# A change to a kernel

A Trainium2 kernel in Tile. Each change is traced through the code before it is run; then its result is given, and at the end why.

## The inputs

From the reference program:

~~~python
kernel_name = 'mk_seq_preln_d1_jaxref_r4_9ed6d1'
_drawn_inputs = setup_inputs
def setup_inputs(seed: int=0):
    np.random.seed(seed)
    _w = jnp.asarray
    def _L0_attn_setup():
        import jax, jax.numpy as jnp
        import numpy as np
        DIM = 256
        HEADS = 16
        DIM_HEAD = 64
        DIM_INNER = HEADS * DIM_HEAD
        def rms_norm(x, gamma):
            eps = 1e-12
            norm = jnp.maximum(jnp.linalg.norm(x, axis=-1, keepdims=True), eps)
            return x / norm * x.shape[-1] ** 0.5 * (gamma + 1.0)
        key = jax.random.key(seed)
        k1, k2, k3 = jax.random.split(key, 3)
        x = jax.random.normal(k1, (2, 512, DIM), dtype=jnp.float32)
        gamma = jnp.zeros((DIM,), dtype=jnp.float32)
        w_qkv = jax.random.normal(k2, (DIM, DIM_INNER * 3), dtype=jnp.float32) * DIM ** (-0.5)
        w_out = jax.random.normal(k3, (DIM_INNER, DIM), dtype=jnp.float32) * DIM_INNER ** (-0.5)
        return {'x': x, 'gamma': gamma, 'w_qkv': w_qkv, 'w_out': w_out}
    _L0_attn_in = _L0_attn_setup()
    def _L0_ffn_setup():
        import jax, jax.numpy as jnp
        import numpy as np
        NUM_EXPERTS = 8
        TOP_K = 2
        key = jax.random.key(seed)
        ks = jax.random.split(key, 4)
        B, S, H, F = (4, 1024, 256, 1024)
        x = jax.random.normal(ks[0], (B, S, H), dtype=jnp.float32)
        router_w = jax.random.normal(ks[1], (H, NUM_EXPERTS), dtype=jnp.float32) * 0.02
        w1 = jax.random.normal(ks[2], (H, F), dtype=jnp.float32) * 0.02
        b1 = jnp.zeros((F,), dtype=jnp.float32)
        w2 = jax.random.normal(ks[3], (F, H), dtype=jnp.float32) * 0.02
        b2 = jnp.zeros((H,), dtype=jnp.float32)
        return {'x': x, 'router_w': router_w, 'w1': w1, 'b1': b1, 'w2': w2, 'b2': b2}
    _L0_ffn_in = _L0_ffn_setup()
    _d = {'L0_attn_x': _L0_attn_in['x'], 'L0_attn_gamma': _L0_attn_in['gamma'], 'L0_attn_w_qkv': _L0_attn_in['w_qkv'], 'L0_attn_w_out': _L0_attn_in['w_out'], 'L0_ffn_router_w': _L0_ffn_in['router_w'], 'L0_ffn_w1': _L0_ffn_in['w1'], 'L0_ffn_b1': _L0_ffn_in['b1'], 'L0_ffn_w2': _L0_ffn_in['w2'], 'L0_ffn_b2': _L0_ffn_in['b2']}
    _x0 = _d['L0_attn_x']
    _d['L0_attn_x'] = jax.random.normal(jax.random.fold_in(jax.random.key(seed), 1), (8, 512, 256), dtype=_x0.dtype)
    del _x0
    return _d
def setup_inputs(seed=0):
    import zlib
    import numpy as np
    out = dict(_drawn_inputs(seed))
    spreads = {'L0_attn_gamma': (0.0, 0.416), 'L0_ffn_b1': (0.0, 0.1), 'L0_ffn_b2': (0.0, 0.1)}
    factors = {'L0_ffn_router_w': 8.0}
    for name, (base, spread) in spreads.items():
        noise = np.random.default_rng([zlib.crc32(name.encode()), seed]).standard_normal(out[name].shape)
        drawn = base * np.exp(spread * noise) if base else spread * noise
        out[name] = jnp.asarray(drawn.astype(out[name].dtype))
    for name, factor in factors.items():
        out[name] = (out[name] * factor).astype(out[name].dtype)
    return out
~~~

## The kernel

This version passes the check below.

~~~python
from contextlib import ExitStack
from math import log
import concourse.bass as bass
import concourse.tile as tile
from concourse import mybir
from concourse.bass import ts
from concourse.masks import make_identity
from concourse._compat import with_exitstack
F32 = mybir.dt.float32
F32R = mybir.dt.float32r
F16 = mybir.dt.float16
U32 = mybir.dt.uint32
AF = mybir.ActivationFunctionType
ALU = mybir.AluOpType
AX = mybir.AxisListType
PSUM = bass.MemoryType.PSUM
DRAM = bass.MemoryType.DRAM
HEADS = 16
DH = 64
LN_EPS = 1e-5
NORM_EPS = 1e-12
P = 128
LAG = 4
RING = 2
VW = 130
WARM = 40
EARLY = 3
XB = 3
class Ordered:
    def __init__(self, tc, engine, on=False):
        self.tc, self.engine, self.on, self.last = tc, engine, on, None
    def __getattr__(self, name):
        method = getattr(self.engine, name)
        def issue(*args, **kw):
            i = method(*args, **kw)
            if self.on:
                if self.last is not None:
                    self.tc.add_manual_dep(
                        i.ins, self.last.name,
                        mybir.DependencyInfo(
                            mybir.DependencyClass.NoSync, mybir.DependencyReason.DATA
                        ),
                        reason="order",
                    )
            self.last = i.ins
            return i
        return issue
class Core:
    def __init__(self, tc):
        nc = tc.nc
        self.tensor = Ordered(tc, nc.tensor, True)
        self.vector, self.scalar = Ordered(tc, nc.vector), Ordered(tc, nc.scalar)
        self.gpsimd, self.sync = Ordered(tc, nc.gpsimd), Ordered(tc, nc.sync)
    def keep_order(self, on):
        for e in (self.vector, self.scalar, self.gpsimd, self.sync):
            e.on = on
@with_exitstack
def preln_block(
    ctx: ExitStack,
    tc: tile.TileContext,
    x: bass.AP,
    gamma: bass.AP,
    w_qkv: bass.AP,
    w_out: bass.AP,
    router_w: bass.AP,
    w1: bass.AP,
    b1: bass.AP,
    w2: bass.AP,
    b2: bass.AP,
    out: bass.AP,
):
    nc = Core(tc)
    nc.keep_order(True)
    B, S, D = x.shape
    INNER = HEADS * DH
    NE = router_w.shape[1]
    NF = w1.shape[1] // P
    NT = S // P
    NC = D // P
    NP = HEADS // 2
    NTA = B * NT
    const = ctx.enter_context(tc.tile_pool(name="const", bufs=1))
    stat = ctx.enter_context(tc.tile_pool(name="stat", bufs=1))
    tiny = ctx.enter_context(tc.tile_pool(name="tiny", bufs=3))
    stage = ctx.enter_context(tc.tile_pool(name="stage", bufs=6))
    dram = ctx.enter_context(tc.tile_pool(name="dram", bufs=1, space=DRAM))
    xr = x.rearrange("b (t p) d -> b p t d", p=P)
    outr = out.rearrange("b (t p) d -> b p t d", p=P)
    xs = {}
    def load_x(b, queues=(nc.sync,)):
        xs[b] = const.tile([P, NT, D], F32, tag="x", name=f"x{b}", bufs=XB)
        for i, q in enumerate(queues):
            rows = ts(i, NT // len(queues))
            q.dma_start(out=xs[b][:, rows, :], in_=xr[b][:, rows, :])
    def staged(name, src, eng, shape=(NC, 512)):
        t = stage.tile([P, *shape], F32, tag="stage", name=name)
        eng.dma_start(out=t, in_=src)
        return t
    wqkv_r = w_qkv.rearrange("(c p) f -> p c f", p=P)
    load_x(0, (nc.sync, nc.scalar))
    gam = const.tile([P, NC], F32, name="gam")
    nc.sync.dma_start(out=gam, in_=gamma.rearrange("(c p) -> p c", p=P))
    raw = {}
    for name, off, eng in (
        ("q0", 0, nc.scalar), ("k0", INNER, nc.sync), ("v0", 2 * INNER, nc.sync),
        ("v1", 2 * INNER + 512, nc.sync), ("q1", 512, nc.sync), ("k1", INNER + 512, nc.sync),
    ):
        raw[name] = staged(f"w_{name}", wqkv_r[:, :, off : off + 512], eng)
    for b in range(1, XB):
        load_x(b)
    w_r = const.tile([P, NC, NE], F32, name="w_r")
    b_1 = const.tile([P, NF], F32, name="b_1")
    b_2 = const.tile([P, D], F32, name="b_2")
    def load_small():
        nc.sync.dma_start(out=w_r, in_=router_w.rearrange("(c p) e -> p c e", p=P))
        nc.sync.dma_start(out=b_1, in_=b1.rearrange("(c p) -> p c", p=P))
        nc.sync.dma_start(out=b_2, in_=b2.partition_broadcast(P))
    ident = const.tile([P, P], F32, name="ident")
    make_identity(tc.nc, ident)
    halves = const.tile([P, 2, NT], F32, name="halves")
    nc.vector.memset(halves[:, 0, :], -0.5)
    nc.vector.memset(halves[:, 1, :], 0.5)
    ones = const.tile([P, P], F32R, name="ones")
    nc.vector.memset(ones.bitcast(F32), 1.0)
    gam1 = const.tile([P, NC], F32, name="gam1")
    first = const.tile([P, 1], F32, name="first")
    nc.scalar.activation(first, ones[:, 0:1].bitcast(F32), AF.Exp)
    wqk = [const.tile([P, NC, 2, INNER], F32R, tag=f"big{i}", name=f"wqk{i}") for i in range(2)]
    wr = const.tile([P, NC, 2 * NE], F32R, name="wr")
    def split(hi, lo, src, eng):
        nc.scalar.copy(hi, src)
        return lambda: eng.tensor_tensor(lo, src, hi.bitcast(F32), ALU.subtract)
    def part_qk(n, half, c):
        hi, lo = (w[:, c, "qk".index(n), ts(half, 512)] for w in wqk)
        return hi, lo, raw[f"{n}{half}"][:, c]
    x2d = [dram.tile([P, NT, D], F32, tag=f"x2_{b}", name=f"x2_{b}") for b in range(B)]
    yTd = [dram.tile([P, NC, 2, S], F32, tag=f"yT_{b}", name=f"yT_{b}") for b in range(B)]
    comb = stat.tile([P, B, NT], F32, name="comb")
    with ExitStack() as att:
        work = att.enter_context(tc.tile_pool(name="work", bufs=1))
        e_p = att.enter_context(tc.tile_pool(name="e", bufs=3))
        hl_p = att.enter_context(tc.tile_pool(name="hl", bufs=4))
        o_p = att.enter_context(tc.tile_pool(name="o", bufs=2))
        ps_s = att.enter_context(tc.tile_pool(name="ps_s", bufs=2, space=PSUM))
        ps_o = att.enter_context(tc.tile_pool(name="ps_o", bufs=1, space=PSUM))
        ps_m = att.enter_context(tc.tile_pool(name="ps_m", bufs=3, space=PSUM))
        QK = [
            [work.tile([P, 2, S], F32R, tag=f"{n}{r}", name=f"{n}{r}") for n in ("QT", "KT")]
            for r in range(RING)
        ]
        VT = [work.tile([P, HEADS, VW], F16, tag=f"VT{r}", name=f"VT{r}") for r in range(NT)]
        wv = [work.tile([P, NC, INNER], F32R, tag=f"wv{i}", name=f"wv{i}") for i in range(2)]
        wo = [work.tile([P, NP, D], F32R, tag=f"wo{i}", name=f"wo{i}") for i in range(2)]
        xnT, O, OT, po, hT = {}, {}, {}, {}, {}
        made = {}
        def done(*what):
            made[what] = made.get(what, 0) + 1
        def need(n, *what):
            assert made.get(what, 0) == n, (what, made.get(what))
        def bank(name):
            return ps_m.tile([P, S], F32, tag="pm", name=name)
        scales, wsq = {}, {}
        def square_wv(c, j):
            if j not in wsq:
                wsq[j] = stage.tile([P, NC, 512], F32R, tag="stage", name=f"wsq{j}")
            nc.scalar.activation(
                wsq[j][:, c, :], raw[f"v{j}"][:, c, :], AF.Square, scale=gam1[:, c : c + 1]
            )
        def sum_wv(j):
            pn = bank(f"pn{j}")
            for i in range(4):
                for c in range(NC):
                    nc.tensor.matmul(
                        pn[:, 2 * i : 2 * i + 2], wsq[j][:, c, ts(i, P)], ones[:, 0:2],
                        start=(c == 0 and i == 0), stop=(c == NC - 1), skip_group_check=True,
                    )
            return None, lambda: find_scales(j, pn[:, 0:8].rearrange("p (i two) -> p i two", two=2))
        def find_scales(j, pn):
            v = nc.vector
            n2 = stat.tile([P, 4], F32, name=f"n2_{j}")
            v.tensor_scalar(n2, pn[:, :, 0], 1e-30, 1e36, ALU.max, ALU.min)
            u = stat.tile([P, 4], U32, name=f"u_{j}")
            v.tensor_scalar(u, n2.bitcast(U32), 23, None, ALU.logical_shift_right)
            v.tensor_scalar(u, u, 3, None, ALU.add)
            v.tensor_scalar(u, u, 1, None, ALU.logical_shift_right)
            s = stat.tile([P, 4], U32, name=f"s_{j}")
            v.tensor_scalar(s, u, -1, 202, ALU.mult, ALU.add)
            si = stat.tile([P, 4], U32, name=f"si_{j}")
            v.tensor_scalar(si, u, 52, None, ALU.add)
            v.tensor_scalar(s, s, 23, None, ALU.logical_shift_left)
            v.tensor_scalar(si, si, 23, None, ALU.logical_shift_left)
            scales[j] = s.bitcast(F32), si.bitcast(F32)
        diag = {}
        def place_scales(j):
            diag[j] = stage.tile([P, 4, P], F32R, tag="stage", name=f"dg{j}")
            for i in range(4):
                nc.scalar.activation(
                    diag[j][:, i, :], ident, AF.Copy, scale=scales[j][0][:, i : i + 1]
                )
        def spread_scales(j):
            ps = bank(f"ps{j}")
            for i in range(4):
                nc.tensor.matmul(ps[:, ts(i, P)], ones, diag[j][:, i, :], start=True, stop=True)
            return None, lambda: [scale_wv(c, j, ps) for c in range(NC)]
        def scale_wv(c, j, ps):
            rv = raw[f"v{j}"][:, c, :]
            nc.vector.tensor_tensor(rv, rv, ps, ALU.mult)
            done("scaled", c, j)
        def split_qk1(n, c, eng):
            split(*part_qk(n, 1, c), eng)()
            done("wqk")
        def split_wv(c, j, eng):
            need(1, "scaled", c, j)
            cols = ts(j, 512)
            split(wv[0][:, c, cols], wv[1][:, c, cols], raw[f"v{j}"][:, c, :], eng)()
            done("wv", j)
        raw_o = {}
        def load_wo(j):
            wo_r = w_out.rearrange("(c p) d -> p c d", p=P)
            raw_o[j] = staged(f"w_o{j}", wo_r[:, ts(j, 4), :], nc.sync, (4, D))
        def split_wo(k):
            t = raw_o[k // 4][:, k % 4, :]
            nc.vector.tensor_scalar(t, t, scales[k // 4][1][:, k % 4 : k % 4 + 1], None, ALU.mult)
            split(wo[0][:, k, :], wo[1][:, k, :], t, nc.vector)()
            done("wo", k // 4)
        def split_wr():
            split(wr[:, :, 0:NE], wr[:, :, NE : 2 * NE], w_r, nc.vector)()
            done("wr")
        norm1, norm2 = {}, {}
        def new_norm(norm, b, tag):
            norm[b] = [tiny.tile([P, NT], F32, tag=f"{n}{tag}", name=n) for n in ("nm", "ssq")]
        def square(nm, ssq, xt, t):
            sq = e_p.tile([P, D], F32, tag="sq", name="sq", bufs=1)
            c = slice(t, t + 1)
            nc.scalar.activation(sq, xt[:, t, :], AF.Square, bias=nm[:, c], accum_out=ssq[:, c])
        def sums1(b, t):
            if b not in norm1:
                norm1[b] = [tiny.tile([P, NT, 2], F32, tag="mv", name="mv")]
            stats = tiny.tile([P, 6], F32, tag="stats", name="stats")
            nc.vector.bn_stats(stats, xs[b][:, t, :])
            nc.vector.bn_aggr(norm1[b][0][:, t, :], stats)
        def scale1(b):
            var = norm1[b][0][:, :, 1]
            t = tiny.tile([P, 2, NT], F32, tag="pow1", name="pow1")
            nc.vector.tensor_scalar_add(t[:, 0, :], var, LN_EPS)
            nc.vector.tensor_scalar(t[:, 1, :], var, float(D), 1e-30, ALU.mult, ALU.max)
            nc.gpsimd.tensor_tensor(t, t, halves, ALU.pow)
            norm1[b] += [None, t[:, 1, :], t[:, 0, :]]
        def scale1_rest(b):
            norm, rstd = norm1[b][2:]
            nc.vector.tensor_mul(norm, norm, rstd)
            nc.vector.tensor_scalar_max(norm, norm, NORM_EPS)
            nc.vector.reciprocal(norm, norm)
            nc.vector.scalar_tensor_tensor(norm, rstd, float(D) ** 0.5, norm, ALU.mult, ALU.mult)
        xn = {}
        def normalize(norm, b, t, tag):
            if t == 0:
                xn[tag, b] = work.tile([P, NT, D], F32, tag="xn", name=f"{tag}{b}")
            nm, _, sc = norm[b][:3]
            done("xn", tag, b)
            c = slice(t, t + 1)
            mean, op = (nm[:, t, 0:1], ALU.subtract) if tag == "x" else (nm[:, c], ALU.add)
            eng = nc.vector if (tag, b) == ("x", 0) else nc.gpsimd
            eng.tensor_scalar(
                xn[tag, b][:, t, :], xs[b][:, t, :], mean, sc[:, c], op, ALU.mult
            )
        def transpose_x(b, c):
            if c == 0:
                xnT[b] = work.tile([P, NC, 2, S], F32R, tag="xnT", bufs=2, name=f"xnT{b}")
            pt = bank("pt")
            need(NT, "xn", "x", b)
            for t in range(NT):
                nc.tensor.transpose(pt[:, ts(t, P)], xn["x", b][:, t, ts(c, P)], ident)
            g = gam1[:, c : c + 1]
            hi, lo = xnT[b][:, c, 0, :], xnT[b][:, c, 1, :]
            return (
                lambda: nc.scalar.activation(hi, pt, AF.Copy, scale=g),
                lambda: (
                    nc.vector.scalar_tensor_tensor(
                        lo, pt, g, hi.bitcast(F32), ALU.mult, ALU.subtract
                    ),
                    done("xnT", b),
                ),
            )
        PARTS = ((0, 0), (1, 0), (0, 1))
        def make_v(b, t, j):
            pm = bank("pv")
            need(NC, "xnT", b)
            need(NC, "wv", j)
            assert b == 0 or made.get(("pv", b - 1), 0) >= 16 * (j + 1)
            k = 0
            for c in range(NC):
                for i, m in PARTS:
                    nc.tensor.matmul(
                        pm, xnT[b][:, c, i, ts(t, P)], wv[m][:, c, ts(j, 512)],
                        start=(k == 0), stop=(k == 3 * NC - 1),
                    )
                    k += 1
            vt = VT[t][:, 8 * j : 8 * j + 8, :]
            src = pm.rearrange("p (h e) -> p h e", e=DH)
            return (
                lambda: nc.scalar.copy(vt[:, :, 0:DH], src),
                lambda: (
                    nc.vector.tensor_tensor(
                        vt[:, :, DH + 2 : VW], src, vt[:, :, 0:DH], ALU.subtract
                    ),
                    done("v", b, j),
                ),
            )
        def project_qk(pair, n):
            b, p = divmod(pair, NP)
            need(NC, "xnT", b)
            if p >= NP // 2:
                need(2 * NC, "wqk")
            pm = bank("pqk")
            for k in range(3 * NC):
                c, (i, m) = k // 3, PARTS[k % 3]
                nc.tensor.matmul(
                    pm, wqk[m][:, c, n, ts(p, P)], xnT[b][:, c, i, :],
                    start=(k == 0), stop=(k == 3 * NC - 1),
                )
            dst = QK[pair % RING][n]
            hi, lo, scale = dst[:, 0, :], dst[:, 1, :], (DH**-0.5, 1.0)[n]
            return (
                lambda: nc.scalar.activation(hi, pm, AF.Copy, scale=scale),
                lambda: (
                    nc.vector.scalar_tensor_tensor(
                        lo, pm, scale, hi.bitcast(F32), ALU.mult, ALU.subtract
                    ),
                    done("qk", pair),
                ),
            )
        def scores(n):
            pair, t = divmod(n, NT)
            need(2, "qk", pair)
            q, k = QK[pair % RING]
            ps = ps_s.tile([P, 2, S], F32, tag="ps", name="ps")
            for j, (i, m) in enumerate(PARTS):
                for h in range(2):
                    r = ts(h, DH)
                    nc.tensor.matmul(
                        ps[:, h, :], q[r, i, ts(t, P)], k[r, m, :], start=(j == 0), stop=(j == 2)
                    )
            mx = tiny.tile([P, 2], F32, tag="mx", name="mx", bufs=4)
            e = e_p.tile([P, 2, S], F32, tag="e", name="e")
            hl = hl_p.tile([P, 2, 2, S], F16, tag="hl", name="hl")
            hT[n] = hl_p.tile([P, 2, 2, NT, P], F16, tag="hT", name="hT")
            def top():
                nc.vector.tensor_reduce(mx, ps, AX.X, ALU.max, negate=True)
            def exp():
                for h in range(2):
                    nc.scalar.activation(e[:, h, :], ps[:, h, :], AF.Exp, bias=mx[:, h : h + 1])
            def high():
                nc.scalar.copy(hl[:, 0], e)
            def low():
                for h in range(2):
                    nc.gpsimd.tensor_tensor(hl[:, 1, h], e[:, h, :], hl[:, 0, h], ALU.subtract)
                nc.sync.dma_start(
                    out=hT[n].rearrange("p i h c q -> p (i h c) q"),
                    in_=hl.rearrange("p i h s -> p (i h s)"),
                    transpose=True,
                )
            return top, exp, high, low
        def weigh(n):
            pair, t = divmod(n, NT)
            b, p = divmod(pair, NP)
            need(NT, "v", b, p // 4)
            done("pv", b)
            if t % 2 == 0:
                po[n // 2] = ps_o.tile([P, 2, 2, DH + 1], F32, tag="po", name="po")
            dst, a = po[n // 2][:, t % 2], hT.pop(n)
            for h in range(2):
                for c in range(NT):
                    v = VT[c][:, 2 * p + h, :]
                    for i, w, m in ((0, v[:, 0 : DH + 1], DH + 1), (0, v[:, DH + 2 : VW], DH),
                                    (1, v[:, 0 : DH + 1], DH + 1)):
                        nc.tensor.matmul(
                            dst[:, h, 0:m], a[:, i, h, c, :], w,
                            start=(t % 2 == 0 and h == 0 and c == 0 and i == 0 and m == DH + 1),
                            stop=(t % 2 == 1 and h == 1 and c == NT - 1 and i == 1),
                            skip_group_check=True,
                        )
        def divide(k):
            pair, t = k // 2, k % 2 * 2
            rden = tiny.tile([P, 2, 2, 1], F32, tag="rden", name="rden")
            nc.vector.reciprocal(rden, po[k][:, :, :, DH : DH + 1])
            if t == 0:
                O[pair] = o_p.tile([P, NT, 2, DH], F32, tag="O", name=f"O{pair}")
            nc.vector.tensor_tensor(
                O[pair][:, t : t + 2], po.pop(k)[:, :, :, 0:DH],
                rden.to_broadcast([P, 2, 2, DH]), ALU.mult,
            )
            done("O", pair)
        def transpose_o(pair):
            need(2, "O", pair)
            pt = bank("pot")
            o = O.pop(pair).rearrange("p t h d -> p t (h d)")
            for t in range(NT):
                nc.tensor.transpose(pt[:, ts(t, P)], o[:, t, :], ident)
            OT[pair] = stage.tile([P, 2, S], F32R, tag="stage", name=f"OT{pair}")
            hi, lo = OT[pair][:, 0, :], OT[pair][:, 1, :]
            return (
                lambda: nc.scalar.copy(hi, pt),
                lambda: (
                    nc.vector.tensor_tensor(lo, pt, hi.bitcast(F32), ALU.subtract),
                    done("o", pair // 4),
                ),
            )
        def project(b, half, t):
            pm = bank("pp")
            need(NP // 2, "o", 2 * b + half)
            need(NP // 2, "wo", half)
            k = 0
            for p in range(half * NP // 2, (half + 1) * NP // 2):
                o = OT[b * NP + p]
                for i, m in PARTS:
                    nc.tensor.matmul(
                        pm[:, :D], o[:, i, ts(t, P)], wo[m][:, p, :],
                        start=(k == 0), stop=(k == 3 * NP // 2 - 1),
                    )
                    k += 1
            xt = xs[b][:, t, :]
            if half == 0:
                return None, lambda: nc.vector.tensor_tensor(xt, pm[:, :D], xt, ALU.add)
            if t == 0:
                new_norm(norm2, b, 2)
            nm = norm2[b][0][:, t : t + 1]
            def add():
                nc.vector.scalar_tensor_tensor(
                    xt, pm[:, :D], 1.0, xt, ALU.mult, ALU.add, accum_out=nm
                )
                nc.vector.tensor_scalar_mul(nm, nm, -1.0 / D)
                if t == NT - 1:
                    nc.gpsimd.dma_start(out=x2d[b], in_=xs[b])
            return None, add
        def square2(b, t):
            square(*norm2[b][:2], xs[b], t)
        def scale2(b):
            t = tiny.tile([P, NT], F32, tag="pow2", name="pow2")
            nc.vector.tensor_scalar(t, norm2[b][1], 1.0 / D, LN_EPS, ALU.mult, ALU.add)
            nc.gpsimd.tensor_tensor(t, t, halves[:, 0, :], ALU.pow)
            norm2[b].append(t)
        yTs, lgT = {}, {}
        def transpose_y(b, c):
            py = bank("py")
            need(NT, "xn", "y", b)
            for t in range(NT):
                nc.tensor.transpose(py[:, ts(t, P)], xn["y", b][:, t, ts(c, P)], ident)
            yT = stage.tile([P, 2, S], F32R, tag="stage", name=f"yT{b}_{c}")
            yTs[b, c] = yT
            hi, lo = yT[:, 0, :], yT[:, 1, :]
            def high():
                nc.scalar.copy(hi, py)
            def low():
                nc.vector.tensor_tensor(lo, py, hi.bitcast(F32), ALU.subtract)
                done("yT", b)
                nc.gpsimd.dma_start(out=yTd[b][:, c], in_=yT.bitcast(F32))
            return high, low
        def router_logits(b):
            pl = bank("pl")
            need(NC, "yT", b)
            need(1, "wr")
            for c in range(NC):
                yT = yTs.pop((b, c))
                nc.tensor.matmul(
                    pl[0 : 2 * NE, :], wr[:, c, :], yT[:, 0, :],
                    start=(c == 0), stop=False, skip_group_check=True,
                )
                nc.tensor.matmul(
                    pl[0:NE, :], wr[:, c, 0:NE], yT[:, 1, :],
                    start=False, stop=(c == NC - 1), skip_group_check=True,
                )
            lgT[b] = e_p.tile([2 * NE, S], F32, tag="sq", name="lgT", bufs=1)
            return lambda: nc.scalar.copy(lgT[b], pl[0 : 2 * NE, :]), None
        def transpose_logits(b):
            pr = bank("pr")
            for t in range(NT):
                nc.tensor.transpose(
                    pr[:, ts(t, 2 * NE)], lgT[b][:, ts(t, P)], ident[0 : 2 * NE, 0 : 2 * NE]
                )
            lg = tiny.tile([P, NT, 2 * NE], F32, tag="lg", name="lg")
            lgs[b] = lg
            return None, lambda: nc.vector.tensor_copy(lg, pr[:, 0 : NT * 2 * NE])
        lgs = {}
        def route(b):
            prob = tiny.tile([P, NT, NE], F32, tag="prob", name="prob")
            one = tiny.tile([P, NT, 1], F32, tag="one", name="one")
            best = tiny.tile([P, NT, 8], F32, tag="best", name="best")
            tops, v = best[:, :, 0:2], nc.vector
            ones8 = one.to_broadcast([P, NT, NE])
            def best_of(t):
                v.max(best[:, t, :], prob[:, t, :])
            return [
                lambda: v.tensor_tensor(
                    prob, lgs[b][:, :, 0:NE], lgs[b][:, :, NE : 2 * NE], ALU.add
                ),
                lambda: v.tensor_reduce(one, prob, AX.X, ALU.max),
                lambda: v.tensor_tensor(prob, prob, ones8, ALU.subtract),
                lambda: nc.scalar.activation(prob, prob, AF.Exp),
                lambda: v.tensor_reduce(one, prob, AX.X, ALU.add),
                lambda: v.reciprocal(one, one),
                lambda: v.tensor_tensor(prob, prob, ones8, ALU.mult),
                lambda: [best_of(t) for t in range(NT)],
                lambda: v.tensor_reduce(one, tops, AX.X, ALU.add),
                lambda: v.reciprocal(one, one),
                lambda: v.tensor_tensor(tops, tops, one.to_broadcast([P, NT, 2]), ALU.mult),
                lambda: v.tensor_reduce(comb[:, b, :], tops, AX.X, ALU.add),
            ]
        routes = {}
        def route_step(b, k):
            if k == 0:
                routes[b] = route(b)
            routes[b][k]()
        def both(fn, *args):
            for part in fn(*args):
                if part is not None:
                    part()
        cold = e_p.tile([P, 256], F16, tag="sq", name="cold", bufs=1)
        nc.gpsimd.memset(cold, 0.0)
        warm = bank("warm")
        for i in range(WARM):
            nc.tensor.matmul(warm[:, 0:256], cold[:, 0:P], cold, start=True, stop=True)
        for r in range(NT):
            nc.gpsimd.memset(VT[r][:, :, DH : DH + 2], 1.0)
        for t in range(NT):
            sums1(0, t)
        nc.vector.tensor_scalar_add(gam1, gam, 1.0)
        scale1(0)
        lows = [split(*part_qk("q", 0, c), nc.vector) for c in range(NC)]
        lows += [split(*part_qk("k", 0, c), nc.gpsimd) for c in range(NC)]
        for low in lows:
            low()
        scale1_rest(0)
        for t in range(NT):
            normalize(norm1, 0, t, "x")
        for c in range(NC):
            square_wv(c, 0)
        parts = [transpose_x(0, c) for c in range(NC)]
        for high, _ in parts:
            high()
        for _, low in parts:
            low()
        _, scales0 = sum_wv(0)
        for n in range(2):
            both(project_qk, 0, n)
        scales0()
        place_scales(0)
        NS = B * NP * NT
        units = {}
        def at(step, pos, fn, *args):
            units.setdefault((step, pos), []).append((fn, args))
        at(0, "a", spread_scales, 0)
        for c in range(NC):
            at(0, "d", split_wv, c, 0, (nc.vector, nc.gpsimd)[c])
            at(1, "d", square_wv, c, 1)
            at(3, "d", split_qk1, "q", c, nc.vector)
            at(3, "d", split_qk1, "k", c, (nc.vector, nc.gpsimd)[c])
            at(4, "d", split_wv, c, 1, (nc.vector, nc.gpsimd)[c])
        at(2, "b", sum_wv, 1)
        at(3, "d", place_scales, 1)
        at(4, "a", spread_scales, 1)
        at(3, "d", load_small)
        for j in range(2):
            at(5 + j, "d", load_wo, j)
        at(4, "d", split_wr)
        for k in range(NP):
            at(7 + k // 2, "d", split_wo, k)
        for b in range(B):
            s0 = 16 * b
            for p in range(NP):
                at(s0 + 2 * p - 2, "a", project_qk, b * NP + p, 0)
                at(s0 + 2 * p - 2, "a", project_qk, b * NP + p, 1)
                if (b, p) != (B - 1, NP - 1):
                    at(s0 + 2 * p + 4, "b", transpose_o, b * NP + p)
            for t in range(NT):
                at(s0 + (13, 13, 15, 15)[t], "a", project, b, 0, t)
                at(s0 + (3, 3, 9, 9)[t] if b else (5, 5, 7, 9)[t], "a", make_v, b, t, 1)
                at(s0 + (-5, -5, 1, 1)[t] if b else 1, "a", make_v, b, t, 0)
            if b + 1 < B:
                at(s0 + 2, "d", scale1, b + 1)
                at(s0 + 4, "d", scale1_rest, b + 1)
                for t in range(NT):
                    at(s0 + (21, 21, 23, 23)[t], "a", project, b, 1, t)
                    at(s0 + 21 + t, "d", square2, b, t)
                    at(s0 + t // 2, "d", sums1, b + 1, t)
                    at(s0 + 4 + t // 2, "d", normalize, norm1, b + 1, t, "x")
                at(s0 + 25, "d", scale2, b)
                for t in range(NT):
                    at(s0 + 27 + t // 2, "d", normalize, norm2, b, t, "y")
                if b + XB < B:
                    at(s0 + 30, "d", load_x, b + XB)
                for c in range(NC):
                    at(s0 + 31 + 2 * c, "b", transpose_y, b, c)
                    at(s0 + 7 + 2 * c, "b", transpose_x, b + 1, c)
                at(s0 + 35, "b", router_logits, b)
                at(s0 + 37, "b", transpose_logits, b)
                for k in range(12):
                    at(s0 + (39, 40, 42)[(k > 3) + (k > 7)], "d", route_step, b, k)
        del units[-2, "a"]
        def run(step, pos):
            later = []
            for fn, args in units.pop((step, pos), []):
                parts = fn(*args)
                if parts and pos != "d":
                    later.append(parts)
            return later
        def finish(later):
            for parts in later:
                for part in parts:
                    if part is not None:
                        part()
        yT, x2, hs, res, ffn_w, ffn_raw, wide = {}, {}, {}, {}, {}, {}, {}
        def load_w(n, j):
            if n not in ffn_w:
                shape = [P, 2, NC, NF * P] if n == 1 else [P, 2, NF, D]
                ffn_w[n] = const.tile(shape, F32R, tag=f"big{n - 1}", name=f"w{n}s")
            if n == 1:
                if j == 0:
                    ffn_raw[n] = work.tile([P, 2, NC, 512], F32, tag="xnT", bufs=2, name="w_1")
                t = ffn_raw[n][:, j]
                src = w1.rearrange("(c p) f -> p c f", p=P)[:, :, ts(j, 512)]
            else:
                pool, tag = ((const, "x"), (work, "xn"))[j]
                bufs = {"bufs": XB} if j == 0 else {}
                t = pool.tile([P, NT, D], F32, tag=tag, name=f"w_2{j}", **bufs)
                src = w2.rearrange("(c p) d -> p c d", p=P)[:, ts(j, 4), :]
            nc.sync.dma_start(out=t, in_=src)
            ffn_raw[n, j] = t
        def split_w(n, j, i):
            w, t = ffn_w[n], ffn_raw[n, j]
            if n == 1:
                split(w[:, 0, i, ts(j, 512)], w[:, 1, i, ts(j, 512)], t[:, i, :], nc.vector)()
            else:
                r, q = slice(4 * j + 2 * i, 4 * j + 2 * i + 2), slice(2 * i, 2 * i + 2)
                split(w[:, 0, r, :], w[:, 1, r, :], t[:, q, :], nc.vector)()
        def load_y(b):
            yT[b] = []
            both_c = work.tile([P, NC, 2, S], F32R, tag="xnT", bufs=2, name=f"y_{b}")
            for c in range(NC):
                t = both_c[:, c]
                nc.sync.dma_start(out=t.bitcast(F32), in_=yTd[b][:, c])
                yT[b].append(t)
        def load_x2(b):
            x2[b] = hl_p.tile([P, NT, D], F32, tag="hl", name=f"x2s_{b}")
            nc.sync.dma_start(out=x2[b], in_=x2d[b])
        def expand(b, f):
            if f < NT and b % 2 == 0:
                if f % 2 == 0:
                    wide[b, f // 2] = work.tile(
                        [P, 2, 2, S], F32R, tag=f"wv{f // 2}", name=f"h{b}_{f}"
                    )
                t = wide[b, f // 2][:, f % 2]
            elif f < NT:
                t = work.tile([P, 2, S], F32R, tag=f"VT{f}", name=f"h{b}_{f}")
            elif b % 2:
                t = hl_p.tile([P, 2, S], F32R, tag="hT", name=f"h{b}_{f}")
            else:
                tag = f"{('QT', 'KT')[f % 2]}{(f - NT) // 2}"
                t = work.tile([P, 2, S], F32R, tag=tag, name=f"h{b}_{f}")
            hs[b, f] = t[:, 0, :], t[:, 1, :]
            ph = ps_s.tile([P, 2, S], F32, tag="ps", name="ph")[:, 0, :]
            k = 0
            for c in range(NC):
                for i, m in PARTS:
                    nc.tensor.matmul(
                        ph, ffn_w[1][:, m, c, ts(f, P)], yT[b][c][:, i, :],
                        start=(k == 0), stop=(k == 3 * NC - 1),
                    )
                    k += 1
            h = e_p.tile([P, S], F32, tag="e", name="h")
            hi, lo = hs[b, f]
            def gelu():
                for dst in (h, hi):
                    nc.scalar.activation(dst, ph, AF.Gelu_apprx_tanh, bias=b_1[:, f : f + 1])
            return gelu, lambda: nc.vector.tensor_tensor(lo, h, hi.bitcast(F32), ALU.subtract)
        def contract(b, t):
            if t == 0:
                res[b] = hl_p.tile([P, NT, D], F32, tag="hl", name=f"res{b}")
            pf = bank("pf")
            k = 0
            for f in range(NF):
                for i, m in PARTS:
                    nc.tensor.matmul(
                        pf[:, :D], hs[b, f][i][:, ts(t, P)], ffn_w[2][:, m, f, :],
                        start=(k == 0), stop=(k == 3 * NF - 1),
                    )
                    k += 1
            r = res[b][:, t, :]
            nc.vector.tensor_tensor(r, pf[:, :D], b_2, ALU.add)
            nc.vector.scalar_tensor_tensor(
                r, r, comb[:, b, t : t + 1], x2[b][:, t, :], ALU.mult, ALU.add
            )
            nc.sync.dma_start(out=outr[b][:, t, :], in_=r)
        ND = NS // 2
        for j in range(2):
            at(ND - 6, "d", load_w, 1, j)
            at(ND - 5 + 6 * j, "d", load_w, 2, j)
        for n in (1, 2):
            for j in range(2):
                for i in range(2):
                    at(ND - 2 + j + (n - 1) * (1 + j), "d", split_w, n, j, i)
        at(ND - 1, "d", load_y, 0)
        for f in range(EARLY):
            at(ND + f // 2, "b", expand, 0, f)
        lows = []
        def take_lows():
            for low in lows:
                low()
            lows.clear()
        def take_highs(groups):
            for high, low in groups:
                if high is not None:
                    high()
                if low is not None:
                    lows.append(low)
        for d in range(ND + LAG // 2 + 1):
            steps = [scores(n) for n in (2 * d, 2 * d + 1)] if d < ND else []
            for top, _, _, _ in steps:
                top()
            take_lows()
            groups = run(d, "a")
            for _, exp, _, _ in steps:
                exp()
            take_highs(groups)
            take_lows()
            for _, _, high, low in steps:
                high()
                low()
            w = 2 * d - LAG
            if 0 <= w < NS:
                weigh(w)
                weigh(w + 1)
                divide(w // 2)
            take_highs(run(d, "b"))
            run(d, "d")
        take_lows()
        for d in range(ND + LAG // 2 + 1, ND + 30):
            for pos in "abd":
                finish(run(d, pos))
        b = B - 1
        tail = []
        for t in range(NT):
            tail += [(both, project, b, 1, t), None]
        tail += [(square2, b, t) for t in range(NT)] + [(scale2, b), None, None]
        tail += [(normalize, norm2, b, t, "y") for t in range(NT)] + [None, None]
        for c in range(NC):
            tail += [(both, transpose_y, b, c), None]
        tail += [(both, router_logits, b), None, None, (both, transpose_logits, b), None]
        tail += [(route_step, b, k) for k in range(12)]
        nc.scalar.activation(first, ones[:, 0:1].bitcast(F32), AF.Gelu_apprx_tanh)
        later = expand(0, EARLY)
        both(transpose_o, B * NP - 1)
        finish([later])
        def step(fn, *args):
            fn(*args)
            if tail:
                item = tail.pop(0)
                if item is not None:
                    item[0](*item[1:])
        for bb in range(B + 1):
            for k in range(NT):
                for f in (2 * k, 2 * k + 1) if bb < B else ():
                    if bb or f > EARLY:
                        step(both, expand, bb, f)
                if bb > 0:
                    step(contract, bb - 1, k)
                if bb < B and k == 0:
                    load_x2(bb)
                if bb + 1 < B and k == 1:
                    load_y(bb + 1)
        assert not units, units
_INS = [
    "L0_attn_x", "L0_attn_gamma", "L0_attn_w_qkv", "L0_attn_w_out", "L0_ffn_router_w",
    "L0_ffn_w1", "L0_ffn_b1", "L0_ffn_w2", "L0_ffn_b2",
]
_OUTS = [((8, 512, 256), "float32")]
def kernel(**inputs):
    import numpy as _np
    import concourse.bacc as _bacc
    import concourse.tile as _tile
    from concourse import mybir as _mybir
    from concourse.bass_utils import run_bass_kernel_spmd as _run
    nc = _bacc.Bacc("TRN2", target_bir_lowering=False, num_devices=1)
    arrays, args = {}, []
    for name in _INS:
        a = _np.ascontiguousarray(inputs[name])
        arrays[f"in_{name}_dram"] = a
        args.append(
            nc.dram_tensor(
                f"in_{name}_dram", a.shape, _mybir.dt.from_np(a.dtype), kind="ExternalInput"
            ).ap()
        )
    for i, (shape, dtype) in enumerate(_OUTS):
        dt = _mybir.dt.from_np(_np.dtype(dtype))
        args.append(nc.dram_tensor(f"out_{i}_dram", shape, dt, kind="ExternalOutput").ap())
    with _tile.TileContext(nc, schedule_with_timeline_sim=True) as tc:
        preln_block(tc, *args)
    r = _run(nc, [arrays], core_ids=[0])
    got = tuple(r.results[0][f"out_{i}_dram"] for i in range(len(_OUTS)))
    return got[0]
~~~

## The check

Each version is built for the chip and then run in the instruction-level simulator with its race detector on. The run must end, and the outputs must be finite and agree with the reference within bounds. A version can fail by a data race, a semaphore race, a deadlock, NaN or inf, wrong values, a read of memory that it has not written, or a refusal by the build. The simulator fills memory that was never written with NaN and refuses most reads of bytes that still belong to an earlier tile. Tile gives a tile its slot at its first write; tiles of one tag take their slots in the order in which the code first writes them, while other ready work may be reordered; a deadlock over slots is found when the kernel is built. The race detector takes semaphore waits and drains, with what follows from them, as order. Queue order serves between TensorE's matmuls and transposes, except in the row-tile case below; on another engine it does not order a compute instruction's write after an earlier compute instruction's read, whatever the distance. It also counts as data races, when nothing orders them, two engines on one PSUM bank and 32-partition quadrant, reads included; two matmuls from different row tiles of one tiling mode into one bank and quadrant; and two Pool instructions in which different Q7 cores both read or both write the same 16 partitions, the cores being counted from each operand's start partition. A wait on an engine's compute instruction covers its earlier compute instructions. Most reads of SBUF or PSUM bytes last written under another tensor's name are refused, padding included.

## Change 1, to the kernel above

~~~diff
--- before.py
+++ after.py
@@ -23,7 +23,7 @@
 LAG = 4
 RING = 2
 VW = 130
-WARM = 40
+WARM = 80
 EARLY = 3
 XB = 3
 class Ordered:
@@ -219,9 +219,10 @@
             wo_r = w_out.rearrange("(c p) d -> p c d", p=P)
             raw_o[j] = staged(f"w_o{j}", wo_r[:, ts(j, 4), :], nc.sync, (4, D))
         def split_wo(k):
-            t = raw_o[k // 4][:, k % 4, :]
-            nc.vector.tensor_scalar(t, t, scales[k // 4][1][:, k % 4 : k % 4 + 1], None, ALU.mult)
-            split(wo[0][:, k, :], wo[1][:, k, :], t, nc.vector)()
+            t, f = raw_o[k // 4][:, k % 4, :], scales[k // 4][1][:, k % 4 : k % 4 + 1]
+            hi, lo = wo[0][:, k, :], wo[1][:, k, :]
+            nc.scalar.activation(hi, t, AF.Copy, scale=f)
+            nc.gpsimd.scalar_tensor_tensor(lo, t, f, hi.bitcast(F32), ALU.mult, ALU.subtract)
             done("wo", k // 4)
         def split_wr():
             split(wr[:, :, 0:NE], wr[:, :, NE : 2 * NE], w_r, nc.vector)()
@@ -527,12 +528,12 @@
         nc.vector.tensor_scalar_add(gam1, gam, 1.0)
         scale1(0)
         lows = [split(*part_qk("q", 0, c), nc.vector) for c in range(NC)]
-        lows += [split(*part_qk("k", 0, c), nc.gpsimd) for c in range(NC)]
         for low in lows:
             low()
         scale1_rest(0)
         for t in range(NT):
             normalize(norm1, 0, t, "x")
+        lows = [split(*part_qk("k", 0, c), nc.vector) for c in range(NC)]
         for c in range(NC):
             square_wv(c, 0)
         parts = [transpose_x(0, c) for c in range(NC)]
@@ -540,22 +541,26 @@
             high()
         for _, low in parts:
             low()
+        for low in lows:
+            low()
         _, scales0 = sum_wv(0)
-        for n in range(2):
-            both(project_qk, 0, n)
+        parts = [project_qk(0, n) for n in range(2)]
         scales0()
+        for high, low in parts:
+            high()
+            low()
         place_scales(0)
+        lows = [spread_scales(0)[1]]
         NS = B * NP * NT
         units = {}
         def at(step, pos, fn, *args):
             units.setdefault((step, pos), []).append((fn, args))
-        at(0, "a", spread_scales, 0)
         for c in range(NC):
-            at(0, "d", split_wv, c, 0, (nc.vector, nc.gpsimd)[c])
+            at(0, "e", split_wv, c, 0, nc.gpsimd)
             at(1, "d", square_wv, c, 1)
-            at(3, "d", split_qk1, "q", c, nc.vector)
-            at(3, "d", split_qk1, "k", c, (nc.vector, nc.gpsimd)[c])
-            at(4, "d", split_wv, c, 1, (nc.vector, nc.gpsimd)[c])
+            at(3, "d", split_qk1, "q", c, nc.gpsimd)
+            at(3, "d", split_qk1, "k", c, nc.gpsimd)
+            at(4, "d", split_wv, c, 1, nc.gpsimd)
         at(2, "b", sum_wv, 1)
         at(3, "d", place_scales, 1)
         at(4, "a", spread_scales, 1)
@@ -629,10 +634,10 @@
         def split_w(n, j, i):
             w, t = ffn_w[n], ffn_raw[n, j]
             if n == 1:
-                split(w[:, 0, i, ts(j, 512)], w[:, 1, i, ts(j, 512)], t[:, i, :], nc.vector)()
+                split(w[:, 0, i, ts(j, 512)], w[:, 1, i, ts(j, 512)], t[:, i, :], nc.gpsimd)()
             else:
                 r, q = slice(4 * j + 2 * i, 4 * j + 2 * i + 2), slice(2 * i, 2 * i + 2)
-                split(w[:, 0, r, :], w[:, 1, r, :], t[:, q, :], nc.vector)()
+                split(w[:, 0, r, :], w[:, 1, r, :], t[:, q, :], (nc.gpsimd, nc.vector)[j])()
         def load_y(b):
             yT[b] = []
             both_c = work.tile([P, NC, 2, S], F32R, tag="xnT", bufs=2, name=f"y_{b}")
@@ -693,16 +698,14 @@
             nc.sync.dma_start(out=outr[b][:, t, :], in_=r)
         ND = NS // 2
         for j in range(2):
-            at(ND - 6, "d", load_w, 1, j)
+            at(ND - 8, "d", load_w, 1, j)
             at(ND - 5 + 6 * j, "d", load_w, 2, j)
-        for n in (1, 2):
-            for j in range(2):
-                for i in range(2):
-                    at(ND - 2 + j + (n - 1) * (1 + j), "d", split_w, n, j, i)
-        at(ND - 1, "d", load_y, 0)
+            for i in range(2):
+                at(ND - 4 + j, "d", split_w, 1, j, i)
+                at(ND - 2 + 3 * j, "d", split_w, 2, j, i)
+        at(ND - 3, "d", load_y, 0)
         for f in range(EARLY):
-            at(ND + f // 2, "b", expand, 0, f)
-        lows = []
+            at(ND + f // 2, "a", expand, 0, f)
         def take_lows():
             for low in lows:
                 low()
@@ -721,6 +724,7 @@
             groups = run(d, "a")
             for _, exp, _, _ in steps:
                 exp()
+            run(d, "e")
             take_highs(groups)
             take_lows()
             for _, _, high, low in steps:
@@ -735,7 +739,7 @@
             run(d, "d")
         take_lows()
         for d in range(ND + LAG // 2 + 1, ND + 30):
-            for pos in "abd":
+            for pos in "aebd":
                 finish(run(d, pos))
         b = B - 1
         tail = []
~~~

### Trace

1. Hunks in order.
 - `WARM` goes from 40 to 80: more matmuls into the `warm` bank.
 - `split_wo`: the in-place scaling and split become one ACT copy with `scale=f` plus one Pool `scalar_tensor_tensor`; `raw_o`, `wo`, `scales[..][1]`.
 - Prologue: the k0 split moves after `normalize`, its low part to VectorE after the xnT lows; `wqk`, tag `stage`.
 - Both `project_qk(0, n)` are issued before `scales0()`; `spread_scales(0)` moves from step 0 "a" to the prologue, its low part waiting in `lows`; tag `pm`.
 - `split_wv(c,0)` moves to a new position "e"; several low parts move to Pool.
 - `split_w` engines change to Pool, except n=2, j=1.
 - FFN steps: `load_w(1,j)` at 120, `split_w(1,j)` at 124+j, `split_w(2,j)` at 126 and 129, `load_y(0)` at 125, `expand` at "a" of 128 and 129 (ND = 8·8·4/2 = 128). Tags `xnT`, `big0`, `big1`, `wv0`, `wv1`, `ps`, `e`.
 - `lows = []` is removed; `run(d, "e")` is added, and "e" joins the drain loop.

2. `WARM`. Each trip writes `warm[:, 0:256]` from `cold`, which `nc.gpsimd.memset(cold, 0.0)` fills first. All are TensorE writes with start and stop set. Nothing reads the bank, and the count only costs time.

3. `split_wo`. Does the new pair have legal operands? `t` is [128,256] fp32 SBUF, `f` a [128,1] fp32 view of `si`, `hi` and `lo` fp32r SBUF. No PSUM operand reaches Pool. A per-partition pointer scale on ACTIVATE is stated in the Trainium skill's ScalarE page. Whether Pool takes a two-op scalar-tensor-tensor is not said there; the kernel already gives Pool `tensor_scalar` with two pointer scalars and `tensor_tensor`. This remains a small build risk. Values: `si` has only exponent bits, so t·f is exact barring range ends, and `lo` = t·f − hi as before. `t` is no longer scaled in place, and `hi` and `lo` each scale it once. `find_scales` for j=1 runs at step 3 and the first use of `scales[1]` is at step 9 (k=4), so f exists.

4. k0 split. Do matmuls read `wqk` low columns before they are written? The list `lows = [split(*part_qk("k", 0, c), nc.vector) ...]` issues the ACT copies at once; the second `for low in lows` writes the low parts before `sum_wv(0)` and before `project_qk(0, n)`. All four q/k, c pairs are written in program order ahead of the reads, so Tile sees read after write.

5. Stage slots in the prologue: six slots hold q0, k0, v0, v1, q1, k1. `wsq0` is first written by `square_wv` on ACT and needs a slot; q0 is released by its VectorE lows, issued earlier, which wait only on earlier ACT copies. Could ACT block itself? The k0 ACT copies stand before `square_wv`, and k0's lows are not needed for q0's slot. `diag[0]` next takes k0 (lows issued earlier on VectorE) or the slot of `wsq0` after `sum_wv`. `wsq1` at step 1 has another free one. No cycle.

6. PSUM `pm`, three slots in order: warm, pt, pt, pn0, pqk, pqk, ps0. pn0 reuses the slot of warm, the pqk pair those of the two pt, and ps0 takes the slot of pn0 after `scales0()` has read it. VectorE order is: xnT lows, k lows, `find_scales`, pqk lows. pqk matmuls wait for xnT and wqk only, `find_scales` for `sum_wv` only. ACT then does the pqk highs and `diag`, and PE runs ps0. Queue orders agree, so nothing waits backwards. ps0 and two pqk of step 0 fill three slots.

7. Who runs the scaling of v0? `lows = [spread_scales(0)[1]]` keeps the lambda; `take_lows` closes over the same name, and nothing rebinds it now that `lows = []` is gone. Step 0: scores(0), scores(1), tops, `take_lows` (`done("scaled", c, 0)` twice), "a", exps, then `run(d, "e")` with `need(1, "scaled", c, j)` satisfied. Its ACT copy reads v0 after the VectorE multiply. `make_v(0, t, 0)` at step 1 "a" needs `("wv", 0)` equal to 2, which step 0 "e" gave. j=1: `sum_wv` at 2 "b", `find_scales` at 3, `place_scales` at 3 "d", `spread_scales` at 4 "a", its low in step 4's second `take_lows`, `split_wv` at 4 "d". `split_qk1` gives 4 at step 3, needed from step 6.

8. Stage later: OT0 to OT3 at steps 4, 6, 8, 10 with two `raw_o` make six at most; `raw_o[0]` frees after step 8 and `raw_o[1]` after 10, OT4 comes at 12. Pool finishing these later delays but depends on nothing of OT4.

9. FFN weights. Does `w1s` overwrite `wqk0` while it is still read? The last `project_qk` is pair 63 at 112+14−2 = 124 "a". `split_w(1, 0, i)` runs at 124 "d", after it in program order; the slot passes only when those matmuls release it. `w2s` on `big1` is first written at 126. Here the order holds.

10. `xnT`, two slots. xnT6 is last read by pair 55 at 96+12 = 108; `w_1` loads at 120 "d". xnT7 is read through 124 "a"; `load_y(0)` at 125 "d" takes that slot (or the slot of `w_1` after `split_w(1,1)`, which is appended earlier in 125 "d"). The transposing sync DMAs of step 126 queue behind this load, and it waits only for work of 124 and 125. `yTd[0]` was written around steps 31 to 34. y_1 follows in the tail after the splits.

11. `load_w(2,0)` at 123 precedes its split at 126. `load_w(2,1)` and `split_w(2,1)` share 129 "d", with the load appended first. The `xn` slot frees with `transpose_y(6,1)` at 129 "b", ahead of "d".

12. `expand` at "a": f=0,1 at 128, f=2 at 129. Its inputs are complete at 125. `ps` slots are free after the exps of 127; gelu runs through `take_highs`, lows through `take_lows`. `wv` was last read at 121, so `wide[0,0]` and `wide[0,1]` fit. f=3 in the tail uses `wide[0,1]`, created by f=2. Units all drain, so the assert holds.

13. No fault was followed to a failure. The riskiest new access is the write of `w1s` into `wqk0` at step 124; it closes with `at(s0 + 2 * p - 2, "a", project_qk, ...)` coming before "d" of the same step. The Pool two-op instruction is the remaining doubt. The forecast is a pass.

Verdict before the run: it passes the check (chance of passing: 87 in 100).

### Result

The version was refused by the build.

~~~text
ValueError: I-1199: Engine Pool is invalid for TensorScalarPtr instruction. Must be DVE. A scalar_tensor_tensor runs only on the Vector engine (DVE), and the compiler refuses the program. Use nc.vector.scalar_tensor_tensor
  line 739, in preln_block: run(d, "d")
  line 608, in run: parts = fn(*args)
  line 225, in split_wo: nc.gpsimd.scalar_tensor_tensor(lo, t, f, hi.bitcast(F32), ALU.mult, ALU.subtract)
  line 35, in issue: i = method(*args, **kw)
~~~

## Trying a fix

Step 3 of the trace already named this risk. I-1199 refuses, as a TensorScalarPtr on Pool, the `nc.gpsimd.scalar_tensor_tensor` at line 225 in `split_wo`. The repair tried here runs that instruction on VectorE; every other printed `scalar_tensor_tensor` already does.

~~~diff
--- before.py
+++ after.py
@@ -223,5 +223,5 @@
             hi, lo = wo[0][:, k, :], wo[1][:, k, :]
             nc.scalar.activation(hi, t, AF.Copy, scale=f)
-            nc.gpsimd.scalar_tensor_tensor(lo, t, f, hi.bitcast(F32), ALU.mult, ALU.subtract)
+            nc.vector.scalar_tensor_tensor(lo, t, f, hi.bitcast(F32), ALU.mult, ALU.subtract)
             done("wo", k // 4)
         def split_wr():
~~~

VectorE takes this instruction, and `t`, `f`, `hi` and `lo` all start at partition 0. The ACT copy precedes it and `scales` are found earlier, so no new cycle arises. `raw_o` is still released by steps 8 and 10, before OT4 at step 12 needs a stage slot. The residual risk is a fault in the moved FFN loads or the step 0 scaling that the refusal hid; the slot counts there close. Chance of passing: 88 in 100.

The patched version passed the check.

The run confirms that with the fused instruction on `nc.vector` the build accepts `split_wo`, and that the rest of the change, in this combination, passes the check; no hunk was tested alone, and the patched version was not run on a chip. The patch cures the fault. It gives up only the move of this low part to Pool; the ACT copy with `scale=f` and the other moves stay.

## Why change 1 failed

The rule that decides the case comes from the message: a `scalar_tensor_tensor` is a Vector-engine instruction, whatever its shapes, values or place in the order. Before the change `split_wo` scaled `t` and subtracted on `nc.vector`, as two separate instructions, so the fused form never reached Pool.

On a chip. The build refuses this version, so no program exists and nothing reaches a chip.

The trace in hindsight. Step 3 reached the right line and asked the right question, then left it open as "a small build risk", because Pool already ran `tensor_scalar` and `tensor_tensor`. Those are other instructions and vouch for nothing about the fused one.

The rule itself comes from the message, but the code held a hint: every `scalar_tensor_tensor` before the change is on `nc.vector`, while `normalize` and `low` in `scores` give Pool only `tensor_scalar` and `tensor_tensor`. An instruction form new to its engine deserved a much larger share of the forecast than step 13 gave it. The rest of the forecast agrees with the pass of the patched version.

Step 3 also says that "the first use of `scales[1]` is at step 9", which holds only for `scales[1][1]`: `place_scales` reads `scales[1][0]` at step 3 "d", after `find_scales` has run in that step. This slip has no part in the refusal.

To carry over. When a change moves an instruction to another engine, or fuses two into one there, check that this exact instruction is allowed on that engine; its separate parts running there in the passing code does not show that the fused form may. A `scalar_tensor_tensor` belongs on the Vector engine only, as the message states.
